# Reordering of the layer-0 prologue, the early layer-1 sums and the column-sum products in a raw-semaphore GNN kernel

A Trainium2 kernel in raw Bass, reviewed for correctness before it was run.

## The reference

~~~python
import numpy as np
import jax
import jax.numpy as jnp
def _softmax(x, axis=-1):
    return jax.nn.softmax(x, axis=axis)
def _gelu(x):
    return jax.nn.gelu(x, approximate=True)
def _silu(x):
    return jax.nn.silu(x)
def _sigmoid(x):
    return jax.nn.sigmoid(x)
def _layernorm(x, axis=-1, eps=1e-05):
    m = jnp.mean(x, axis=axis, keepdims=True)
    v = jnp.var(x, axis=axis, keepdims=True)
    return (x - m) / jnp.sqrt(v + eps)
def _scatter_add(tgt, idx, src, axis=0):
    return tgt.at[idx].add(src)
def _segment_sum(src, seg, n):
    return jax.ops.segment_sum(src, seg, n)
kernel_name = 'mk_adj_preln_d2_adj_r2_13f6dd'
def setup_inputs(seed: int=0):
    np.random.seed(seed)
    _w = jnp.asarray
    def _rec_inputs():
        import jax
        import jax.numpy as jnp
        _gk = jax.random.key(seed)
        x = 0.5 + 0.2887 * jax.random.normal(jax.random.fold_in(_gk, 1), (2048, 512), jnp.float32)
        _a = jax.random.bernoulli(jax.random.fold_in(_gk, 2), 0.0078125, (2048, 2048))
        _a = jnp.logical_or(_a, jnp.swapaxes(_a, -1, -2))
        _a = jnp.logical_or(_a, jnp.eye(2048, dtype=bool))
        _af = _a.astype(jnp.float32)
        _af = _af * jax.random.uniform(jax.random.fold_in(_gk, 3), (2048, 2048), jnp.float32, 0.05, 1)
        adj = _af
        return (x, adj)
    x, adj = _rec_inputs()
    def _L0_gnn_setup():
        import jax, jax.numpy as jnp
        import numpy as np
        NBITS = 4
        N_NODES = 4096
        IN_F = 512
        OUT_F = 512
        def _act_quant(x, alpha, b):
            n = float(2 ** b - 1)
            xd = x / alpha
            xc = jnp.minimum(xd, 1.0)
            xq = jnp.round(xc * n) / n
            return xq * alpha
        def _weight_quant(w, alpha, b):
            n = float(2 ** b - 1)
            wd = w / alpha
            wc = jnp.clip(wd, -1.0, 1.0)
            wq = jnp.round(jnp.abs(wc) * n) / n * jnp.sign(wc)
            return wq * alpha
        key = jax.random.key(seed)
        k1, k2, k3 = jax.random.split(key, 3)
        stdv = 1.0 / np.sqrt(OUT_F)
        inp = {'input': jax.random.uniform(k1, (N_NODES, IN_F), dtype=jnp.float32), 'adj': jax.random.uniform(k2, (N_NODES, N_NODES), dtype=jnp.float32), 'adj_scaling_factor': jnp.float32(2.0), 'weight': jax.random.uniform(k3, (IN_F, OUT_F), minval=-stdv, maxval=stdv, dtype=jnp.float32), 'wgt_alpha': jnp.float32(3.0), 'act_alpha': jnp.float32(1.0), 'act_alpha2': jnp.float32(1.0)}
        return inp
    _L0_gnn_all = _L0_gnn_setup()
    _L0_gnn_in = {k: v for k, v in _L0_gnn_all.items() if k in ('adj_scaling_factor', 'weight', 'wgt_alpha', 'act_alpha', 'act_alpha2')}
    del _L0_gnn_all
    def _L1_gnn_setup():
        import jax, jax.numpy as jnp
        import numpy as np
        N = 4096
        D = 512
        def adjacent_mat(adj):
            adj = adj + jnp.eye(adj.shape[0], dtype=adj.dtype)
            deg = jnp.sum(adj, axis=1)
            dinv = jnp.where(deg > 0, deg ** (-0.5), 0.0).astype(adj.dtype)
            return dinv[:, None] * adj * dinv[None, :]
        key = jax.random.key(seed)
        k1, k2 = jax.random.split(key)
        x = jax.random.normal(k1, (N, D), dtype=jnp.float32)
        Coefficient2 = 1e-08 * jnp.ones((N, N), dtype=jnp.float32)
        A = jax.random.uniform(k2, (N, N), dtype=jnp.float32)
        return {'x': x, 'Coefficient2': Coefficient2, 'A': A}
    _L1_gnn_all = _L1_gnn_setup()
    _L1_gnn_in = {k: v for k, v in _L1_gnn_all.items() if k in ()}
    del _L1_gnn_all
    return {'x': x, 'adj': adj, 'L0_gnn_adj_scaling_factor': _L0_gnn_in['adj_scaling_factor'], 'L0_gnn_weight': _L0_gnn_in['weight'], 'L0_gnn_wgt_alpha': _L0_gnn_in['wgt_alpha'], 'L0_gnn_act_alpha': _L0_gnn_in['act_alpha'], 'L0_gnn_act_alpha2': _L0_gnn_in['act_alpha2']}
def reference(x, adj, L0_gnn_adj_scaling_factor, L0_gnn_weight, L0_gnn_wgt_alpha, L0_gnn_act_alpha, L0_gnn_act_alpha2):
    import jax
    import jax.numpy as jnp
    def _L0_gnn_ref(input, adj, adj_scaling_factor, weight, wgt_alpha, act_alpha, act_alpha2):
        import jax, jax.numpy as jnp
        import numpy as np
        NBITS = 4
        N_NODES = 4096
        IN_F = 512
        OUT_F = 512
        def _act_quant(x, alpha, b):
            n = float(2 ** b - 1)
            xd = x / alpha
            xc = jnp.minimum(xd, 1.0)
            xq = jnp.round(xc * n) / n
            return xq * alpha
        def _weight_quant(w, alpha, b):
            n = float(2 ** b - 1)
            wd = w / alpha
            wc = jnp.clip(wd, -1.0, 1.0)
            wq = jnp.round(jnp.abs(wc) * n) / n * jnp.sign(wc)
            return wq * alpha
        bit = NBITS
        wb = bit - 1
        mean = jax.lax.stop_gradient(jnp.mean(weight))
        std = jax.lax.stop_gradient(jnp.std(weight, ddof=1))
        w_norm = (weight - mean) / std
        weight_q = _weight_quant(w_norm, wgt_alpha, wb)
        x = _act_quant(input, act_alpha, bit)
        wgt_delta = wgt_alpha / (2 ** (bit - 1) - 1)
        act_delta = act_alpha / (2 ** bit - 1)
        support = jnp.matmul(x / act_delta, weight_q / wgt_delta)
        support = support * act_delta * wgt_delta
        support = jax.nn.relu(support)
        support_q = _act_quant(support, act_alpha2, bit)
        support_delta = act_alpha2 / (2 ** bit - 1)
        output = jnp.matmul(adj / adj_scaling_factor, support_q / support_delta)
        return output * adj_scaling_factor * support_delta
    def _L1_gnn_ref(x, Coefficient2, A):
        import jax, jax.numpy as jnp
        import numpy as np
        N = 4096
        D = 512
        def adjacent_mat(adj):
            adj = adj + jnp.eye(adj.shape[0], dtype=adj.dtype)
            deg = jnp.sum(adj, axis=1)
            dinv = jnp.where(deg > 0, deg ** (-0.5), 0.0).astype(adj.dtype)
            return dinv[:, None] * adj * dinv[None, :]
        A_c = jax.lax.stop_gradient(A)
        adj = adjacent_mat((A_c + A_c.T) * 0.5)
        y = Coefficient2 @ adj
        y = y @ x
        return y
    h = jnp.maximum(_layernorm(x, axis=-1), 0.0)
    x = x + _L0_gnn_ref(h, adj, L0_gnn_adj_scaling_factor, L0_gnn_weight, L0_gnn_wgt_alpha, L0_gnn_act_alpha, L0_gnn_act_alpha2)
    h = jnp.maximum(_layernorm(x, axis=-1), 0.0)
    x = x + _L1_gnn_ref(h, adj, adj)
    return x
_drawn_inputs = setup_inputs
def setup_inputs(seed=0):
    import zlib
    import numpy as np
    out = dict(_drawn_inputs(seed))
    spreads = {}
    factors = {}
    for name, (base, spread) in spreads.items():
        noise = np.random.default_rng([zlib.crc32(name.encode()), seed]).standard_normal(out[name].shape)
        drawn = base * np.exp(spread * noise) if base else spread * noise
        out[name] = jnp.asarray(drawn.astype(out[name].dtype))
    for name, factor in factors.items():
        out[name] = (out[name] * factor).astype(out[name].dtype)
    return out
~~~

## The kernel before

This version passed the check below.

~~~python
import numpy as np
import concourse.bass as bass
from concourse import mybir
from contextlib import ExitStack
P = 128
N = 2048
D = 512
T = N // P
KD = D // P
W = N // 2
B = W // P
UNITS = 2 * T
PAIR = 2 * N
ACT_LEVELS = 2 ** 4 - 1
WGT_LEVELS = 2 ** 3 - 1
SA = 256.0
SG = 256.0
SZ = 32.0
GROUPS = (0, 2, 6, 10, T)
MAGIC = 1.5 * 2.0 ** 23
EPS = 1e-5
ACT_COPIES = 4
SPILL = 7
def gnn_kernel(nc, x, adj, adj_scale, weight, wgt_alpha, act_alpha, act_alpha2, out):
    f32, f16 = mybir.dt.float32, mybir.dt.float16
    ALU, ACT = mybir.AluOpType, mybir.ActivationFunctionType
    ds = bass.ds
    ctx = ExitStack()
    with ctx:
        def sb(name, cols, dt=f32):
            return ctx.enter_context(nc.sbuf_tensor(name, [P, cols], dt))
        def pb(name, cols, dt=f32):
            return ctx.enter_context(nc.psum_tensor(name, [P, cols], dt))
        def sem(name):
            return ctx.enter_context(nc.semaphore(name))
        z_dram = nc.dram_tensor("z_spill", [T - SPILL, P, 2 * D], f16, kind="Internal").ap()
        at = sb("at", T * PAIR, f16)
        feat = sb("feat", T * D)
        featp = feat[:, :].bitcast(f16)
        small = sb("small", T * D, f16)
        a_in = sb("a_in", 4 * W)
        split = sb("split", 2 * 2 * W, f16)
        tmp = sb("tmp", 2 * D)
        tmpp = tmp[:, :].bitcast(f16)
        ident = sb("ident", P, f16)
        mean_of = sb("mean_of", P)
        scal = sb("scal", 4)
        rec = sb("rec", 4)
        cst = sb("cst", 8)
        c_act, c_sup, c_out, c_wgt = cst[:, 0:1], cst[:, 1:2], cst[:, 2:3], cst[:, 3:4]
        pos_magic, b_wgt = cst[:, 4:5], cst[:, 5:6]
        st = sb("st", 8 * 6)
        mv = sb("mv", T * 2)
        mv3 = mv[:, :].rearrange("p (t two) -> p t two", two=2)
        agg = sb("agg", 2)
        pause = sb("pause", 1)
        mean = sb("mean", T)
        var = sb("var", 2 * T)
        inv = sb("inv", 2 * T)
        nt1 = sb("nt1", 2 * T)
        nt2 = sb("nt2", 2 * T)
        rowsum = sb("rowsum", UNITS)
        mask = sb("mask", T)
        rd = sb("rd", T)
        shift = sb("shift", T)
        cz = sb("cz", T)
        wstat = sb("wstat", 4)
        def late(tile, off, cols, dt):
            v = at[:, tile * PAIR + off:tile * PAIR + off + cols * (2 if dt == f32 else 1)]
            return v.bitcast(f32) if dt == f32 else v
        acc = late(15, 0, N, f32)
        w_raw = late(14, 0, KD * D, f32)
        w_int = late(13, 0, KD * D, f16)
        hq = [late(13, 2048 + 1024 * k, 2 * D, f16) for k in range(2)]
        xq = [late(12, 2048 * k, 2 * D, f32) for k in range(2)]
        sq = [late(11, 2048 * k, 2 * D, f32) for k in range(2)]
        hT = [late(10, 1024 * k, 2 * D, f16) for k in range(2)]
        ps_t = [pb(f"ps_t{k}", W, f16) for k in range(2)]
        ps_u = pb("ps_u", 2 * D)
        ps_uh = ps_u[:, :].bitcast(f16)
        ps_p = pb("ps_p", 2 * D)
        ps_m = pb("ps_m", D)
        ps_idle = pb("ps_idle", P)
        def t_bank(q, part):
            return ps_t[part][:, :] if q % 2 == 0 else ps_uh[:, part * W:(part + 1) * W]
        def sup_banks(m):
            return ps_u if m % 2 == 0 else ps_p
        scal_in = sem("scal_in")
        w_in = [sem("w_in0"), sem("w_in1")]
        x_in = [sem(f"x_in{n}") for n in range(T // 2)]
        a_arr = [sem(f"a_arr{k}") for k in range(4)]
        x1_stored = sem("x1_stored")
        z_stored = [sem("z_stored0"), sem("z_stored1")]
        z_back = [sem(f"z_back{k}") for k in range(T - SPILL)]
        x1_back = [sem("x1_back0"), sem("x1_back1")]
        out_stored = [sem("out_stored0"), sem("out_stored1")]
        consts = sem("consts")
        chain = sem("chain")
        cst_ready = sem("cst_ready")
        var_ready = sem("var_ready")
        sd_ready = sem("sd_ready")
        wst_ready = sem("wst_ready")
        wst_ps = sem("wst_ps")
        w_scaled = sem("w_scaled")
        w_ready = sem("w_ready")
        c_wgt_ready = sem("c_wgt_ready")
        shift_ready = sem("shift_ready")
        xn_ready = sem("xn_ready")
        xq_ready = sem("xq_ready")
        hq_ready = sem("hq_ready")
        hT_ps = sem("hT_ps")
        hT_ready = sem("hT_ready")
        hT_moved = sem("hT_moved")
        sup_ps = sem("sup_ps")
        sup_out = sem("sup_out")
        sup_clamped = sem("sup_clamped")
        sq_ready = sem("sq_ready")
        hi_ready = sem("hi_ready")
        lo_ready = sem("lo_ready")
        thi_ps = sem("thi_ps")
        tlo_ps = sem("tlo_ps")
        athi = sem("athi")
        atlo = sem("atlo")
        acc_done = sem("acc_done")
        col_ps = sem("col_ps")
        prod_done = sem("prod_done")
        prod_free = sem("prod_free")
        gt_ready = sem("gt_ready")
        ghi = sem("ghi")
        g_ready = sem("g_ready")
        sum_ready = sem("sum_ready")
        shi = sem("shi")
        slo = sem("slo")
        half_used = sem("half_used")
        zhi = sem("zhi")
        y_done = sem("y_done")
        block = ctx.enter_context(nc.Block())
        adj_cols = adj.rearrange("(j p) c -> p j c", p=P)
        x_tiles = x.rearrange("(t p) d -> p t d", p=P)
        out_tiles = out.rearrange("(t p) d -> p t d", p=P)
        feat3 = feat[:, :].rearrange("p (t d) -> p t d", d=D)
        def unit_in(k):
            return a_in[:, k * W:(k + 1) * W]
        def part(k, lo):
            return split[:, (2 * k + lo) * W:(2 * k + lo + 1) * W]
        def at_half(r, lo, h):
            return at[:, ds(r * PAIR + lo * N + h * W, W)]
        def at_block(r, lo, j):
            return at[:, ds(r * PAIR + lo * N + j * P, P)]
        def g_part(t, lo):
            return featp[:, ds(t * 2 * D + lo * D, D)]
        def z_part(j, lo):
            if j < SPILL:
                return small[:, (2 * j + lo) * D:(2 * j + lo + 1) * D]
            return g_part(j - SPILL, lo)
        @block.sync
        def _(sp):
            def load_x(n):
                sp.dma_start(feat3[:, 2 * n:2 * n + 2, :], x_tiles[:, 2 * n:2 * n + 2, :]).then_inc(x_in[n], 16)
            for h in range(2):
                sp.dma_start(w_raw[:, 2 * h * D:2 * (h + 1) * D].rearrange("p (k d) -> p k d", d=D),
                             weight.rearrange("(k p) d -> p k d", p=P)[:, 2 * h:2 * h + 2, :]).then_inc(w_in[h], 16)
            load_x(0)
            load_x(1)
            for n, v in enumerate((adj_scale, wgt_alpha, act_alpha, act_alpha2)):
                sp.dma_start(scal[:, n:n + 1], v.partition_broadcast(P)).then_inc(scal_in, 16)
            for n in range(2, T // 2):
                load_x(n)
            def rows(lot, k):
                sp.dma_start(unit_in(k), adj[ds((2 * lot + k // 2) * P, P), (k % 2) * W:(k % 2 + 1) * W])\
                  .then_inc(a_arr[k], 16)
            for k in range(4):
                rows(0, k)
            with sp.Fori(1, UNITS // 4) as lot:
                for k in range(4):
                    sp.wait_ge(hi_ready, 4 * lot + k - 3)
                    sp.wait_ge(lo_ready, 4 * lot + k - 3)
                    sp.wait_ge(acc_done, 4 * lot + k - 3)
                    rows(lot, k)
            def store_x1(n, t, k):
                sp.wait_ge(prod_free, 2 + t + k)
                if not (isinstance(n, int) and n == 0):
                    sp.wait_ge(x1_stored, 16 * n)
                sp.dma_start(out_tiles[:, ds(t, k), :], feat3[:, ds(t, k), :]).then_inc(x1_stored, 16)
            store_x1(0, 0, 4)
            store_x1(1, 4, 4)
            def columns(lot, k):
                sp.dma_start(unit_in(k).rearrange("p (j c) -> p j c", c=P),
                             adj_cols[:, (k % 2) * B:(k % 2 + 1) * B, ds((2 * lot + k // 2) * P, P)])\
                  .then_inc(a_arr[k], 16)
            for k in range(4):
                sp.wait_ge(hi_ready, UNITS - 3 + k)
                sp.wait_ge(lo_ready, UNITS - 3 + k)
                sp.wait_ge(acc_done, UNITS - 3 + k)
                columns(0, k)
            with sp.Fori(0, 4) as k:
                store_x1(k + 2, 2 * k + 8, 2)
            def spill(m, n):
                sp.wait_ge(prod_free, 18 + m + 1)
                sp.dma_start(z_dram[ds(m - SPILL, 1), :, :].rearrange("a p d -> p (a d)"),
                             tmpp[:, n * 2 * D:(n + 1) * 2 * D]).then_inc(z_stored[n], 16)
            def sum_lot(c, last, spills):
                for k in range(4):
                    if not last:
                        sp.wait_ge(slo, 4 * c + k + 1)
                        columns(c + 1, k)
                    if spills and k == 1:
                        spill(2 * c - 1, 1)
                if spills:
                    spill(2 * c, 0)
            with sp.Fori(0, 4) as c:
                sum_lot(c, False, False)
            with sp.Fori(4, 7) as c:
                sum_lot(c, False, True)
            sum_lot(7, True, True)
            spill(T - 1, 1)
            for k in range(T - SPILL):
                m = SPILL + k
                sp.wait_ge(half_used, UNITS - 1 if k < B else UNITS)
                sp.wait_ge(z_stored[m % 2], 16 * ((m - SPILL) // 2 + 1))
                sp.dma_start(featp[:, k * 2 * D:(k + 1) * 2 * D], z_dram[k]).then_inc(z_back[k], 16)
            def load_x1(t, n):
                sp.dma_start(a_in[:, n * D:(n + 1) * D], out[ds(t * P, P), :]).then_inc(x1_back[n], 16)
            def store_out(t, n):
                sp.wait_ge(prod_free, 34 + t + 1)
                sp.dma_start(out[ds(t * P, P), :], a_in[:, (2 + n) * D:(3 + n) * D]).then_inc(out_stored[n], 16)
            sp.wait_ge(slo, UNITS)
            sp.wait_ge(x1_stored, 16 * 6)
            for n in range(2):
                load_x1(n, n)
            with sp.Fori(0, T // 2 - 1) as c:
                for n in range(2):
                    store_out(2 * c + n, n)
                    load_x1(2 * c + n + 2, n)
            for n in range(2):
                store_out(T - 2 + n, n)
            for n in range(2):
                sp.wait_ge(out_stored[n], 16 * (T // 2))
        @block.gpsimd
        def _(pool):
            nc.gpsimd.memset(mean_of[:, :], 1.0 / P).then_inc(consts, 1)
            nc.gpsimd.memset(ident[:, :], 0.0).then_inc(consts, 1)
            pool.wait_ge(consts, 2)
            nc.gpsimd.affine_select(out=ident[:, :], in_=ident[:, :], compare_op=ALU.not_equal, fill=1.0,
                                    base=0, pattern=[[-1, P]], channel_multiplier=1).then_inc(consts, 1)
            def accumulate(lot, k, first):
                half = acc[:, (k % 2) * W:(k % 2 + 1) * W]
                pool.wait_ge(a_arr[k], 16 * (lot + 1))
                if first and k < 2:
                    nc.gpsimd.tensor_scalar(half, unit_in(k), 0.0, 1.0, ALU.add, ALU.mult).then_inc(acc_done, 1)
                else:
                    pool.wait_ge(acc_done, 4 * lot + k - 1)
                    nc.gpsimd.tensor_tensor(half, half, unit_in(k), ALU.add).then_inc(acc_done, 1)
            def rows_out(n):
                pool.wait_ge(xq_ready, n + 1)
                if n >= 2:
                    pool.wait_ge(hT_ps, n - 1)
                nc.gpsimd.tensor_scalar(hq[n % 2], xq[n % 2], -MAGIC, 1.0, ALU.add, ALU.mult).then_inc(hq_ready, 1)
            def support_out(m):
                pool.wait_ge(sup_clamped, m + 1)
                nc.gpsimd.tensor_scalar(small[:, 2 * m * D:2 * (m + 1) * D], sq[m % 2], -MAGIC, 1.0,
                                        ALU.add, ALU.mult).then_inc(sq_ready, 1)
            for n in range(T // 2):
                rows_out(n)
                if n >= 3:
                    support_out(n - 3)
            for k in range(2):
                accumulate(0, k, True)
            for m in range(T // 2 - 3, T // 2):
                support_out(m)
            for k in (2, 3):
                accumulate(0, k, True)
            with pool.Fori(1, UNITS // 4) as lot:
                for k in range(4):
                    accumulate(lot, k, False)
        @block.scalar
        def _(act):
            def root(n, a, b):
                act.wait_ge(var_ready, n)
                nc.scalar.activation(nt1[:, a:b] if isinstance(a, int) else nt1[:, ds(a, b)],
                                     var[:, a:b] if isinstance(a, int) else var[:, ds(a, b)],
                                     ACT.Sqrt).then_inc(sd_ready, 1)
            def hi_rows(u, q, lot):
                act.wait_ge(a_arr[q % 4], 16 * (lot + 1))
                if not (isinstance(u, int) and u < 2):
                    act.wait_ge(thi_ps, u - 1)
                    act.wait_ge(lo_ready, u - 1)
                nc.scalar.activation(part(q % 2, 0), unit_in(q % 4), ACT.Copy, scale=SA,
                                     accum_out=rowsum[:, ds(u, 1)]).then_inc(hi_ready, 1)
            def hi_columns(u, r, q):
                act.wait_ge(thi_ps, u + 1)
                nc.scalar.activation(at_half(r, 0, q % 2), t_bank(q, 0), ACT.Copy).then_inc(athi, 1)
            def normalise(n):
                if 2 * n in GROUPS:
                    act.wait_ge(shift_ready, GROUPS.index(2 * n) + 1)
                if n >= 2:
                    act.wait_ge(hq_ready, n - 1)
                for t in (2 * n, 2 * n + 1):
                    last = nc.scalar.activation(xq[n % 2][:, (t % 2) * D:(t % 2 + 1) * D], feat[:, t * D:(t + 1) * D],
                                                ACT.Relu, bias=shift[:, t:t + 1], scale=rd[:, t:t + 1])
                last.then_inc(xn_ready, 1)
            def copy_transposes(m):
                act.wait_ge(hT_ps, m + 1)
                if m >= 2:
                    act.wait_ge(sup_ps, m - 1)
                nc.scalar.activation(hT[m % 2], ps_t[m % 2][:, :], ACT.Copy).then_inc(hT_ready, 1)
            def scale_support(m):
                act.wait_ge(sup_ps, m + 1)
                if m >= 2:
                    act.wait_ge(sq_ready, m - 1)
                nc.scalar.activation(sq[m % 2], sup_banks(m)[:, :], ACT.Identity,
                                     bias=pos_magic, scale=c_sup).then_inc(sup_out, 1)
            def group_root(g):
                root(g + 1, GROUPS[g] + (g > 0), GROUPS[g + 1] + 1)
            group_root(0)
            normalise(0)
            act.wait_ge(c_wgt_ready, 1)
            for h in range(2):
                half = w_raw[:, 2 * h * D:2 * (h + 1) * D]
                nc.scalar.activation(half, half, ACT.Identity, bias=b_wgt, scale=c_wgt).then_inc(w_scaled, 1)
                if h == 0:
                    group_root(1)
            normalise(1)
            copy_transposes(0)
            normalise(2)
            scale_support(0)
            copy_transposes(1)
            group_root(2)
            for n in range(3, T // 2):
                if n <= ACT_COPIES:
                    scale_support(n - 2)
                normalise(n)
                if n <= ACT_COPIES:
                    copy_transposes(n - 1)
                else:
                    scale_support(n - 2)
                if n == 4:
                    group_root(3)
            hi_rows(0, 0, 0)
            hi_rows(1, 1, 0)
            scale_support(T // 2 - 2)
            hi_columns(0, 0, 0)
            scale_support(T // 2 - 1)
            with act.Fori(0, (UNITS - 4) // 4) as b:
                for q in range(4):
                    u = 4 * b + q + 2
                    hi_rows(u, q + 2, b + (q + 2) // 4)
                    hi_columns(u - 1, 2 * b + (q + 1) // 2, q + 1)
            for u in (UNITS - 2, UNITS - 1):
                hi_rows(u, u % 4, u // 4)
                if u == UNITS - 1:
                    act.wait_ge(col_ps, 1)
                hi_columns(u - 1, (u - 1) // 2, u - 1)
            hi_columns(UNITS - 1, T - 1, 1)
            root(5, 0, T + 8)
            def g_hi(first, stored, tiles):
                act.wait_ge(x1_stored, stored)
                for n in range(tiles):
                    act.wait_ge(gt_ready, first + n + 1)
                    nc.scalar.activation(g_part(first + n, 0), tmp[:, (n % 2) * D:(n % 2 + 1) * D],
                                         ACT.Relu).then_inc(ghi, 1)
            def sum_hi(c, k):
                v = 4 * c + k
                act.wait_ge(sum_ready, v + 1)
                if not (isinstance(c, int) and v < 2):
                    act.wait_ge(half_used, v - 1)
                nc.scalar.activation(part(k % 2, 0), unit_in(k), ACT.Copy).then_inc(shi, 1)
            g_hi(0, 16, 4)
            root(6, T + 8, T + 10)
            sum_hi(0, 0)
            sum_hi(0, 1)
            with act.Fori(1, 3) as k:
                g_hi(4 * k, 32 * k, 4)
                root(6 + k, 2 * k + T + 8, 2)
            g_hi(12, 80, 2)
            root(9, T + 14, T + 16)
            g_hi(14, 96, 2)
            def z_hi(m, k, spilled):
                act.wait_ge(half_used, 2 * m + 2)
                if spilled == 2:
                    act.wait_ge(z_stored[k], 8 * (m - SPILL - 1 + k))
                dst = tmpp[:, k * 2 * D:k * 2 * D + D] if spilled else small[:, ds(m * 2 * D, D)]
                nc.scalar.activation(dst, ps_p[:, k * D:(k + 1) * D], ACT.Copy,
                                     scale=cz[:, ds(m, 1)]).then_inc(zhi, 1)
            def act_sums(c, first, spilled):
                if not first:
                    sum_hi(c, 0)
                    sum_hi(c, 1)
                    z_hi(2 * c - 1, 1, spilled)
                sum_hi(c, 2)
                sum_hi(c, 3)
                z_hi(2 * c, 0, spilled)
            act_sums(0, True, 0)
            with act.Fori(1, 4) as c:
                act_sums(c, False, 0)
            act_sums(4, False, 1)
            with act.Fori(5, T // 2) as c:
                act_sums(c, False, 2)
            z_hi(T - 1, 1, 2)
        @block.vector
        def _(dve):
            count = [0]
            def link_at(base, ins, fill=None):
                ins.then_inc(chain, 1)
                if fill:
                    fill()
                dve.wait_ge(chain, base + 1)
                return base + 1
            def link(ins, fill=None):
                count[0] = link_at(count[0], ins, fill)
            def newton(n, a, w, base, fill=()):
                fill = list(fill) + [None] * (5 - len(fill))
                s = (lambda t: t[:, ds(a, w)])
                dve.wait_ge(sd_ready, n)
                base = link_at(base, nc.vector.reciprocal(s(inv), s(nt1)), fill[0])
                base = link_at(base, nc.vector.tensor_tensor(s(nt2), s(inv), s(inv), ALU.mult), fill[1])
                base = link_at(base, nc.vector.tensor_tensor(s(nt2), s(nt2), s(var), ALU.mult), fill[2])
                base = link_at(base, nc.vector.tensor_scalar(s(nt2), s(nt2), -0.5, 1.5, ALU.mult, ALU.add), fill[3])
                return link_at(base, nc.vector.tensor_tensor(s(inv), s(inv), s(nt2), ALU.mult), fill[4])
            nc.vector.memset(pos_magic, MAGIC).then_inc(prod_free, 2)
            def bn(t):
                if t % 2 == 0:
                    dve.wait_ge(x_in[t // 2], 16)
                return nc.vector.bn_stats(st[:, 24 + 6 * (t % 4):30 + 6 * (t % 4)], feat[:, t * D:(t + 1) * D])
            def aggr(n, fill=None):
                for t in (2 * n, 2 * n + 1):
                    last = nc.vector.bn_aggr(mv[:, 2 * t:2 * t + 2], st[:, 24 + 6 * (t % 4):30 + 6 * (t % 4)])
                link(last, fill)
            def group_var(a, b):
                nc.vector.tensor_scalar(var[:, a + 1:b + 1], mv3[:, a:b, 1], EPS, None, ALU.add).then_inc(var_ready, 1)
            def group_scale(n, a, b, fill=()):
                skip = 1 if a else 0
                count[0] = newton(n, a + skip, b - a + 1 - skip, count[0], fill[:5])
                link(nc.vector.tensor_scalar(rd[:, a:b], inv[:, a + 1:b + 1], c_act, None, ALU.mult),
                     fill[5] if len(fill) > 5 else None)
                nc.vector.scalar_tensor_tensor(shift[:, a:b], mv3[:, a:b, 0], -1.0, rd[:, a:b],
                                               ALU.mult, ALU.mult).then_inc(shift_ready, 1)
            def quantise(n):
                dve.wait_ge(xn_ready, n + 1)
                nc.vector.tensor_scalar(xq[n % 2], xq[n % 2], float(ACT_LEVELS), MAGIC, ALU.min, ALU.add)\
                  .then_inc(xq_ready, 1)
            def copy_transposes(m):
                dve.wait_ge(hT_ps, m + 1)
                dve.wait_ge(sup_ps, m - 1)
                nc.vector.tensor_copy(hT[m % 2], ps_t[m % 2][:, :]).then_inc(hT_moved, 1)
            def clip_support(m):
                dve.wait_ge(sup_out, m + 1)
                nc.vector.tensor_scalar(sq[m % 2], sq[m % 2], MAGIC, MAGIC + ACT_LEVELS, ALU.max, ALU.min)\
                  .then_inc(sup_clamped, 1)
            def round_weights(h):
                half = w_raw[:, 2 * h * D:2 * (h + 1) * D]
                dve.wait_ge(w_scaled, h + 1)
                return nc.vector.tensor_scalar(half, half, MAGIC, MAGIC + WGT_LEVELS, ALU.add, ALU.min)
            def weights_out(h):
                nc.vector.tensor_scalar(w_int[:, 2 * h * D:2 * (h + 1) * D], w_raw[:, 2 * h * D:2 * (h + 1) * D],
                                        MAGIC - WGT_LEVELS, -MAGIC, ALU.max, ALU.add).then_inc(w_ready, 1)
            for k in range(KD):
                if k % 2 == 0:
                    dve.wait_ge(w_in[k // 2], 16)
                last = nc.vector.bn_stats(st[:, 6 * k:6 * k + 6], w_raw[:, k * D:(k + 1) * D])
            link(last)
            nc.vector.bn_aggr(wstat[:, 0:2], st[:, 0:6 * KD]).then_inc(wst_ready, 1)
            bn(0)
            dve.wait_ge(wst_ready, 1)
            dve.wait_ge(wst_ps, 1)
            link(nc.vector.tensor_tensor(wstat[:, 2:3], wstat[:, 0:1], ps_m[:, 0:1], ALU.subtract))
            nc.vector.scalar_tensor_tensor(wstat[:, 3:4], wstat[:, 2:3], wstat[:, 2:3], wstat[:, 1:2],
                                           ALU.mult, ALU.add).then_inc(wst_ready, 1)
            link(bn(1))
            aggr(0)
            dve.wait_ge(wst_ps, 2)
            nc.vector.tensor_scalar(var[:, 0:1], ps_m[:, 1:2], float(D * D) / float(D * D - 1), None, ALU.mult)
            group_var(GROUPS[0], GROUPS[1])
            dve.wait_ge(scal_in, 64)
            link(nc.vector.reciprocal(rec[:, :], scal[:, :]), lambda: bn(2))
            def scales():
                nc.vector.tensor_scalar(c_act, rec[:, 2:3], float(ACT_LEVELS), None, ALU.mult)
                nc.vector.tensor_scalar(c_sup, scal[:, 2:3], scal[:, 1:2], 1.0 / WGT_LEVELS, ALU.mult, ALU.mult)
                nc.vector.tensor_scalar(c_out, rec[:, 0:1], scal[:, 0:1], scal[:, 3:4], ALU.mult, ALU.mult)
            def more_scales():
                nc.vector.tensor_scalar(c_sup, c_sup, rec[:, 3:4], None, ALU.mult)
                nc.vector.tensor_scalar(c_out, c_out, 1.0 / (ACT_LEVELS * SA), None, ALU.mult)
            def weights_scale():
                nc.vector.tensor_scalar(c_wgt, inv[:, 0:1], rec[:, 1:2], float(WGT_LEVELS), ALU.mult, ALU.mult)
            group_scale(1, GROUPS[0], GROUPS[1], [scales, None, more_scales, None, None, weights_scale])
            link(bn(3))
            nc.vector.tensor_scalar(b_wgt, ps_m[:, 0:1], c_wgt, -1.0, ALU.mult, ALU.mult).then_inc(c_wgt_ready, 1)
            aggr(1, lambda: bn(4))
            link(bn(5))
            aggr(2)
            group_var(GROUPS[1], GROUPS[2])
            quantise(0)
            group_scale(2, GROUPS[1], GROUPS[2])
            round_weights(0)
            link(round_weights(1))
            weights_out(0)
            weights_out(1)
            quantise(1)
            bn(6)
            link(bn(7))
            aggr(3, lambda: bn(8))
            quantise(2)
            link(bn(9))
            aggr(4)
            group_var(GROUPS[2], GROUPS[3])
            group_scale(3, GROUPS[2], GROUPS[3], [lambda: bn(10)])
            clip_support(0)
            link(bn(11))
            aggr(5, lambda: bn(12))
            quantise(3)
            link(bn(13))
            aggr(6, lambda: bn(14))
            clip_support(1)
            link(bn(15))
            aggr(7)
            group_var(GROUPS[3], GROUPS[4])
            quantise(4)
            group_scale(4, GROUPS[3], GROUPS[4])
            for n in range(ACT_COPIES + 1, T // 2):
                quantise(n)
                copy_transposes(n - 1)
                clip_support(n - 3)
            copy_transposes(T // 2 - 1)
            def lo_rows(u, q):
                dve.wait_ge(hi_ready, u + 1)
                if not (isinstance(u, int) and u < 2):
                    dve.wait_ge(tlo_ps, u - 1)
                nc.vector.scalar_tensor_tensor(part(q % 2, 1), unit_in(q % 4), SA, part(q % 2, 0),
                                               ALU.mult, ALU.subtract).then_inc(lo_ready, 1)
            def lo_columns(u, r, q):
                dve.wait_ge(tlo_ps, u + 1)
                nc.vector.tensor_copy(at_half(r, 1, q % 2), t_bank(q, 1)).then_inc(atlo, 1)
            def x1_tile(r, bank, base):
                dve.wait_ge(prod_done, r + 1)
                xr = feat[:, ds(r * D, D)]
                nc.vector.scalar_tensor_tensor(xr, bank, c_out, xr, ALU.mult, ALU.add).then_inc(prod_free, 1)
                dve.wait_ge(prod_free, r + 3)
                nc.vector.memset(pause[:, :], 0.0)
                base = link_at(base, nc.vector.bn_stats(st[:, 0:6], xr))
                nc.vector.memset(pause[:, :], 0.0)
                base = link_at(base, nc.vector.bn_aggr(agg[:, :], st[:, 0:6]))
                nc.vector.tensor_copy(mean[:, ds(r, 1)], agg[:, 0:1])
                return link_at(base, nc.vector.tensor_scalar(var[:, ds(T + r, 1)], agg[:, 1:2], EPS, None, ALU.add))
            PER_TILE = 3
            def dve_rows(b, base):
                for q in range(4):
                    u = 4 * b + q + 2
                    lo_rows(u, q + 2)
                    lo_columns(u - 1, 2 * b + (q + 1) // 2, q + 1)
                    if q == 1 and not isinstance(b, int):
                        x1_tile(b - 1, ps_p[:, ds(((b - 1) % 2) * D, D)], base)
            lo_rows(0, 0)
            clip_support(T // 2 - 3)
            lo_rows(1, 1)
            clip_support(T // 2 - 2)
            lo_columns(0, 0, 0)
            clip_support(T // 2 - 1)
            dve_rows(0, None)
            base = count[0]
            with dve.Fori(1, (UNITS - 4) // 4) as b:
                dve_rows(b, base + PER_TILE * (b - 1))
            count[0] = base + PER_TILE * ((UNITS - 4) // 4 - 1)
            for u in (UNITS - 2, UNITS - 1):
                lo_rows(u, u)
                if u == UNITS - 1:
                    dve.wait_ge(col_ps, 1)
                lo_columns(u - 1, (u - 1) // 2, u - 1)
                if u == UNITS - 2:
                    count[0] = x1_tile(T // 2 - 2, ps_p[:, 0:D], count[0])
            lo_columns(UNITS - 1, T - 1, 1)
            rs3 = rowsum[:, :].rearrange("p (t two) -> p t two", two=2)
            link(nc.vector.tensor_tensor(nt2[:, 0:T], rs3[:, :, 0], rs3[:, :, 1], ALU.add))
            link(nc.vector.tensor_scalar(nt2[:, 0:T], nt2[:, 0:T], 0.5 / SA, 1.0, ALU.mult, ALU.add))
            link(nc.vector.scalar_tensor_tensor(nt2[:, 0:T], ps_m[:, 8:8 + T], 0.5 * P, nt2[:, 0:T],
                                                ALU.mult, ALU.add))
            link(nc.vector.tensor_scalar(mask[:, :], nt2[:, 0:T], 0.0, None, ALU.is_gt))
            link(nc.vector.tensor_scalar(var[:, 0:T], nt2[:, 0:T], 1e-30, None, ALU.max))
            count[0] = x1_tile(T // 2 - 1, ps_p[:, D:2 * D], count[0])
            nc.vector.memset(pause[:, :], 0.0).then_inc(var_ready, 1)
            count[0] = newton(5, 0, T + 8, count[0])
            link(nc.vector.tensor_tensor(inv[:, 0:T], inv[:, 0:T], mask[:, :], ALU.mult))
            link(nc.vector.tensor_scalar(cz[:, :], inv[:, 0:T], 0.5 * SZ / (SA * SG), None, ALU.mult))
            link(nc.vector.scalar_tensor_tensor(rd[:, 0:8], inv[:, T:T + 8], SG, inv[:, 0:8], ALU.mult, ALU.mult))
            def g_tiles(first, tiles):
                for a in range(0, tiles, 2):
                    for n in range(2):
                        t = first + a + n
                        if not (isinstance(first, int) and t < 2):
                            dve.wait_ge(g_ready, t - 1)
                        nc.vector.tensor_scalar(tmp[:, n * D:(n + 1) * D], feat[:, ds(t * D, D)],
                                                mean[:, ds(t, 1)], rd[:, ds(t, 1)],
                                                ALU.subtract, ALU.mult).then_inc(gt_ready, 1)
                    for n in range(2):
                        t = first + a + n
                        dve.wait_ge(ghi, t + 1)
                        nc.vector.scalar_tensor_tensor(g_part(t, 1), tmp[:, n * D:(n + 1) * D], 0.0, g_part(t, 0),
                                                       ALU.max, ALU.subtract).then_inc(g_ready, 1)
            def x1_pair(k, base):
                r = 2 * k + 8
                for n in range(2):
                    base = x1_tile(r + n, ps_p[:, n * D:(n + 1) * D], base)
                nc.vector.memset(pause[:, :], 0.0).then_inc(var_ready, 1)
                base = newton(6 + k, T + r, 2, base)
                return link_at(base, nc.vector.scalar_tensor_tensor(
                    rd[:, ds(r, 2)], inv[:, ds(T + r, 2)], SG, inv[:, ds(r, 2)], ALU.mult, ALU.mult))
            PER_PAIR = 12
            def sum_unit(c, k, diag_half, base):
                i, h = 2 * c + k // 2, k % 2
                u = unit_in(k)
                dve.wait_ge(a_arr[k], 16 * (UNITS // 4 + c + 1))
                dve.wait_ge(athi, UNITS)
                base = link_at(base, nc.vector.scalar_tensor_tensor(u, u, SA, at_half(i, 0, h), ALU.mult, ALU.add))
                last = nc.vector.tensor_tensor(u, u, at_half(i, 1, h), ALU.add)
                if h == diag_half:
                    base = link_at(base, last)
                    diag = a_in[:, ds(k * W + (i - B * h) * P, P)]
                    last = nc.vector.scalar_tensor_tensor(diag, ident[:, :], 2 * SA, diag, ALU.mult, ALU.add)
                last.then_inc(sum_ready, 1)
                return base
            def sum_lo(c, k):
                dve.wait_ge(shi, 4 * c + k + 1)
                nc.vector.tensor_tensor(part(k % 2, 1), unit_in(k), part(k % 2, 0), ALU.subtract).then_inc(slo, 1)
            g_tiles(0, 4)
            base = x1_pair(0, count[0])
            assert base == count[0] + PER_PAIR
            dve.wait_ge(consts, 3)
            base = sum_unit(0, 0, 0, base)
            base = sum_unit(0, 1, 0, base)
            sum_lo(0, 0)
            sum_lo(0, 1)
            with dve.Fori(1, 3) as k:
                g_tiles(4 * k, 4)
                x1_pair(k, base + PER_PAIR * (k - 1))
            base = base + 2 * PER_PAIR
            g_tiles(12, 2)
            base = x1_pair(3, base)
            g_tiles(14, 2)
            def z_lo(m, k, spilled):
                dve.wait_ge(zhi, m + 1)
                if spilled:
                    hi, lo = tmpp[:, k * 2 * D:k * 2 * D + D], tmpp[:, k * 2 * D + D:(k + 1) * 2 * D]
                else:
                    hi, lo = small[:, ds(m * 2 * D, D)], small[:, ds(m * 2 * D + D, D)]
                nc.vector.scalar_tensor_tensor(lo, ps_p[:, k * D:(k + 1) * D], cz[:, ds(m, 1)], hi,
                                               ALU.mult, ALU.subtract).then_inc(prod_free, 1)
            def dve_sums(c, first, spilled, diag_half, base):
                if not first:
                    base = sum_unit(c, 0, diag_half, base)
                    base = sum_unit(c, 1, diag_half, base)
                    sum_lo(c, 0)
                base = sum_unit(c, 2, diag_half, base)
                if not first:
                    sum_lo(c, 1)
                    z_lo(2 * c - 1, 1, spilled)
                base = sum_unit(c, 3, diag_half, base)
                sum_lo(c, 2)
                sum_lo(c, 3)
                z_lo(2 * c, 0, spilled)
                return base
            PER_LOT = 6
            base = dve_sums(0, True, False, 0, base)
            with dve.Fori(1, 4) as c:
                dve_sums(c, False, False, 0, base + PER_LOT * (c - 1))
            base = base + 3 * PER_LOT
            with dve.Fori(4, T // 2) as c:
                dve_sums(c, False, True, 1, base + PER_LOT * (c - 4))
            z_lo(T - 1, 1, True)
            def out_tile(c, n):
                t = 2 * c + n
                dve.wait_ge(y_done, t + 1)
                dve.wait_ge(x1_back[n], 16 * (c + 1))
                if not (isinstance(c, int) and c == 0):
                    dve.wait_ge(out_stored[n], 16 * c)
                nc.vector.scalar_tensor_tensor(a_in[:, (2 + n) * D:(3 + n) * D], ps_p[:, n * D:(n + 1) * D],
                                               1.0 / (SA * SZ), a_in[:, n * D:(n + 1) * D],
                                               ALU.mult, ALU.add).then_inc(prod_free, 1)
            for n in range(2):
                out_tile(0, n)
            with dve.Fori(1, T // 2) as c:
                for n in range(2):
                    out_tile(c, n)
        @block.tensor
        def _(pe):
            pe.wait_ge(consts, 3)
            for n, col in enumerate((0, 3)):
                pe.wait_ge(wst_ready, n + 1)
                nc.tensor.matmul(ps_m[:, n:n + 1], mean_of[:, :], wstat[:, col:col + 1], start=True, stop=True)\
                  .then_inc(wst_ps, 1)
            def keep_warm(products):
                for _ in range(products):
                    nc.tensor.matmul(ps_idle[:, 0:P], mean_of[:, :], mean_of[:, :], start=True, stop=True)
            def wait_copied(m):
                if m < ACT_COPIES:
                    pe.wait_ge(hT_ready, m + 1)
                else:
                    pe.wait_ge(hT_moved, m - ACT_COPIES + 1)
            def support(m):
                wait_copied(m)
                if m >= 2:
                    pe.wait_ge(sup_out, m - 1)
                ps = sup_banks(m)
                for t in range(2):
                    for k in range(KD):
                        last = nc.tensor.matmul(ps[:, t * D:(t + 1) * D],
                                                hT[m % 2][:, (t * KD + k) * P:(t * KD + k + 1) * P],
                                                w_int[:, k * D:(k + 1) * D], start=(k == 0), stop=(k == KD - 1))
                last.then_inc(sup_ps, 1)
            def transpose_rows(n):
                pe.wait_ge(hq_ready, n + 1)
                if n >= 2:
                    wait_copied(n - 2)
                for k in range(2 * KD):
                    last = nc.tensor.transpose(ps_t[n % 2][:, k * P:(k + 1) * P], hq[n % 2][:, k * P:(k + 1) * P],
                                               ident[:, :])
                last.then_inc(hT_ps, 1)
            keep_warm(26)
            transpose_rows(0)
            keep_warm(8)
            pe.wait_ge(w_ready, 2)
            support(0)
            for n in (1, 2):
                transpose_rows(n)
                keep_warm(3)
                support(n)
                keep_warm(4)
            transpose_rows(3)
            keep_warm(4)
            for n in range(4, T // 2):
                transpose_rows(n)
                support(n - 1)
            def turn(u, q):
                for lo, ready, freed, done in ((0, hi_ready, athi, thi_ps), (1, lo_ready, atlo, tlo_ps)):
                    pe.wait_ge(ready, u + 1)
                    if not (isinstance(u, int) and u < 2):
                        pe.wait_ge(freed, u - 1)
                    for k in range(B):
                        last = nc.tensor.transpose(t_bank(q, lo)[:, k * P:(k + 1) * P],
                                                   part(q % 2, lo)[:, k * P:(k + 1) * P], ident[:, :])
                    last.then_inc(done, 1)
            wait_copied(T // 2 - 1)
            turn(0, 0)
            support(T // 2 - 1)
            pe.wait_ge(sup_out, T // 2 - 1)
            turn(1, 1)
            pe.wait_ge(sup_out, T // 2)
            pe.wait_ge(sq_ready, T // 2)
            def layer0(r, bank, js):
                if js[0] == 0:
                    pe.wait_ge(prod_free, r + 1)
                    pe.wait_ge(athi, 2 * r + 2)
                    pe.wait_ge(atlo, 2 * r + 2)
                for j in js:
                    for lo in range(2):
                        last = nc.tensor.matmul(bank, at_block(r, lo, j),
                                                small[:, j * D:(j + 1) * D],
                                                start=(j == 0 and lo == 0), stop=(j == T - 1 and lo == 1))
                if js[-1] == T - 1:
                    last.then_inc(prod_done, 1)
            with pe.Fori(0, (UNITS - 4) // 4) as b:
                for q in range(4):
                    turn(4 * b + q + 2, q)
                    layer0(b, ps_p[:, ds((b % 2) * D, D)], list(range(4 * q, 4 * q + 4)))
            turn(UNITS - 2, 0)
            layer0(T // 2 - 1, ps_p[:, D:2 * D], list(range(0, 8)))
            turn(UNITS - 1, 1)
            pe.wait_ge(acc_done, UNITS)
            for j in range(T):
                last = nc.tensor.matmul(ps_m[:, 8 + j:9 + j], acc[:, j * P:(j + 1) * P], mean_of[:, 0:1],
                                        start=True, stop=True)
            last.then_inc(col_ps, 1)
            layer0(T // 2 - 1, ps_p[:, D:2 * D], list(range(8, T)))
            with pe.Fori(T // 4, T // 2) as c:
                for k in range(2):
                    layer0(2 * c + k, ps_p[:, k * D:(k + 1) * D], list(range(T)))
            def second(c, k, first):
                v, i, n = 4 * c + k, 2 * c + k // 2, k // 2
                if k % 2 == 0:
                    pe.wait_ge(prod_free, T + 1 + i)
                pe.wait_ge(slo, v + 1)
                for b in range(B):
                    j = (k % 2) * B + b
                    if first:
                        pe.wait_ge(g_ready, j + 1)
                    for lo, g_lo in ((0, 0), (0, 1), (1, 0)):
                        last = nc.tensor.matmul(ps_p[:, n * D:(n + 1) * D], part(k % 2, lo)[:, b * P:(b + 1) * P],
                                                g_part(j, g_lo), start=(j == 0 and lo + g_lo == 0),
                                                stop=(j == T - 1 and lo == 1))
                last.then_inc(half_used, 1)
            for k in range(4):
                second(0, k, k < 2)
            with pe.Fori(1, T // 2) as c:
                for k in range(4):
                    second(c, k, False)
            def third(c, n, first):
                i = 2 * c + n
                pe.wait_ge(prod_free, 2 * T + 1 + i)
                for j in range(T):
                    if first and j >= SPILL:
                        pe.wait_ge(z_back[j - SPILL], 16)
                    for lo, z_lo in ((0, 0), (0, 1), (1, 0)):
                        last = nc.tensor.matmul(ps_p[:, n * D:(n + 1) * D], at_block(i, lo, j), z_part(j, z_lo),
                                                start=(j == 0 and lo + z_lo == 0), stop=(j == T - 1 and lo == 1))
                last.then_inc(y_done, 1)
            third(0, 0, True)
            third(0, 1, False)
            with pe.Fori(1, T // 2) as c:
                for n in range(2):
                    third(c, n, False)
_INS = ["x", "adj", "L0_gnn_adj_scaling_factor", "L0_gnn_weight", "L0_gnn_wgt_alpha", "L0_gnn_act_alpha",
        "L0_gnn_act_alpha2"]
def kernel(**inputs):
    import concourse.bacc as bacc
    from concourse.bass_utils import run_bass_kernel_spmd
    nc = bacc.Bacc("TRN2", target_bir_lowering=False, num_devices=1)
    arrays, args = {}, []
    for name in _INS:
        a = np.ascontiguousarray(inputs[name])
        if a.ndim == 0:
            a = a.reshape(1)
        arrays[f"in_{name}"] = a
        args.append(nc.dram_tensor(f"in_{name}", a.shape, mybir.dt.from_np(a.dtype), kind="ExternalInput").ap())
    args.append(nc.dram_tensor("out_0", (N, D), mybir.dt.float32, kind="ExternalOutput").ap())
    gnn_kernel(nc, *args)
    r = run_bass_kernel_spmd(nc, [arrays], core_ids=[0])
    return r.results[0]["out_0"]
~~~

## The change

The edit tightens the schedule of a five-engine kernel without changing its arithmetic. Weight rounding, batch statistics and quantisation move into the gaps of the Newton chains on the vector engine, and the scalar engine's prologue is unrolled to match. The first four layer-1 column sums are spread among the x1 pairs and g tiles, which become straight-line code instead of loops. On the tensor engine the wait for the quantised support moves into `layer0`, idle time is filled with `keep_warm(10)`, and the fp32 column-sum products are interleaved with the last half of product 7.

~~~diff
--- before.py
+++ after.py
@@ -325,18 +325,18 @@
             normalise(2)
             scale_support(0)
             copy_transposes(1)
             group_root(2)
-            for n in range(3, T // 2):
-                if n <= ACT_COPIES:
-                    scale_support(n - 2)
+            scale_support(1)
+            normalise(3)
+            copy_transposes(2)
+            normalise(4)
+            scale_support(2)
+            group_root(3)
+            copy_transposes(3)
+            for n in range(ACT_COPIES + 1, T // 2):
                 normalise(n)
-                if n <= ACT_COPIES:
-                    copy_transposes(n - 1)
-                else:
-                    scale_support(n - 2)
-                if n == 4:
-                    group_root(3)
+                scale_support(n - 2)
             hi_rows(0, 0, 0)
             hi_rows(1, 1, 0)
             scale_support(T // 2 - 2)
             hi_columns(0, 0, 0)
@@ -367,12 +367,13 @@
                 nc.scalar.activation(part(k % 2, 0), unit_in(k), ACT.Copy).then_inc(shi, 1)
             g_hi(0, 16, 4)
             root(6, T + 8, T + 10)
             sum_hi(0, 0)
+            g_hi(4, 32, 4)
+            root(7, T + 10, T + 12)
             sum_hi(0, 1)
-            with act.Fori(1, 3) as k:
-                g_hi(4 * k, 32 * k, 4)
-                root(6 + k, 2 * k + T + 8, 2)
+            g_hi(8, 64, 4)
+            root(8, T + 12, T + 14)
             g_hi(12, 80, 2)
             root(9, T + 14, T + 16)
             g_hi(14, 96, 2)
             def z_hi(m, k, spilled):
@@ -489,34 +490,30 @@
             link(bn(5))
             aggr(2)
             group_var(GROUPS[1], GROUPS[2])
             quantise(0)
-            group_scale(2, GROUPS[1], GROUPS[2])
-            round_weights(0)
-            link(round_weights(1))
+            group_scale(2, GROUPS[1], GROUPS[2], [lambda: round_weights(0), lambda: round_weights(1)])
             weights_out(0)
             weights_out(1)
-            quantise(1)
             bn(6)
             link(bn(7))
+            quantise(1)
             aggr(3, lambda: bn(8))
-            quantise(2)
             link(bn(9))
             aggr(4)
             group_var(GROUPS[2], GROUPS[3])
-            group_scale(3, GROUPS[2], GROUPS[3], [lambda: bn(10)])
+            quantise(2)
+            group_scale(3, GROUPS[2], GROUPS[3], [lambda: bn(10), None, lambda: bn(11)])
             clip_support(0)
-            link(bn(11))
             aggr(5, lambda: bn(12))
-            quantise(3)
             link(bn(13))
             aggr(6, lambda: bn(14))
-            clip_support(1)
+            quantise(3)
             link(bn(15))
             aggr(7)
             group_var(GROUPS[3], GROUPS[4])
-            quantise(4)
-            group_scale(4, GROUPS[3], GROUPS[4])
+            clip_support(1)
+            group_scale(4, GROUPS[3], GROUPS[4], [lambda: quantise(4)])
             for n in range(ACT_COPIES + 1, T // 2):
                 quantise(n)
                 copy_transposes(n - 1)
                 clip_support(n - 3)
@@ -594,17 +591,18 @@
                         t = first + a + n
                         dve.wait_ge(ghi, t + 1)
                         nc.vector.scalar_tensor_tensor(g_part(t, 1), tmp[:, n * D:(n + 1) * D], 0.0, g_part(t, 0),
                                                        ALU.max, ALU.subtract).then_inc(g_ready, 1)
-            def x1_pair(k, base):
+            def x1_pair(k, between=None):
                 r = 2 * k + 8
                 for n in range(2):
-                    base = x1_tile(r + n, ps_p[:, n * D:(n + 1) * D], base)
+                    count[0] = x1_tile(r + n, ps_p[:, n * D:(n + 1) * D], count[0])
+                    if n == 0 and between:
+                        between()
                 nc.vector.memset(pause[:, :], 0.0).then_inc(var_ready, 1)
-                base = newton(6 + k, T + r, 2, base)
-                return link_at(base, nc.vector.scalar_tensor_tensor(
-                    rd[:, ds(r, 2)], inv[:, ds(T + r, 2)], SG, inv[:, ds(r, 2)], ALU.mult, ALU.mult))
-            PER_PAIR = 12
+                count[0] = newton(6 + k, T + r, 2, count[0])
+                link(nc.vector.scalar_tensor_tensor(rd[:, r:r + 2], inv[:, T + r:T + r + 2], SG, inv[:, r:r + 2],
+                                                    ALU.mult, ALU.mult))
             def sum_unit(c, k, diag_half, base):
                 i, h = 2 * c + k // 2, k % 2
                 u = unit_in(k)
                 dve.wait_ge(a_arr[k], 16 * (UNITS // 4 + c + 1))
@@ -619,23 +617,28 @@
                 return base
             def sum_lo(c, k):
                 dve.wait_ge(shi, 4 * c + k + 1)
                 nc.vector.tensor_tensor(part(k % 2, 1), unit_in(k), part(k % 2, 0), ALU.subtract).then_inc(slo, 1)
+            def early_sum(k):
+                count[0] = sum_unit(0, k, 0, count[0])
+            def early_sums():
+                early_sum(2)
+                early_sum(3)
             g_tiles(0, 4)
-            base = x1_pair(0, count[0])
-            assert base == count[0] + PER_PAIR
+            x1_pair(0)
             dve.wait_ge(consts, 3)
-            base = sum_unit(0, 0, 0, base)
-            base = sum_unit(0, 1, 0, base)
+            early_sum(0)
+            g_tiles(4, 4)
+            x1_pair(1)
             sum_lo(0, 0)
+            early_sum(1)
             sum_lo(0, 1)
-            with dve.Fori(1, 3) as k:
-                g_tiles(4 * k, 4)
-                x1_pair(k, base + PER_PAIR * (k - 1))
-            base = base + 2 * PER_PAIR
+            g_tiles(8, 4)
+            x1_pair(2)
             g_tiles(12, 2)
-            base = x1_pair(3, base)
+            x1_pair(3, early_sums)
             g_tiles(14, 2)
+            base = count[0]
             def z_lo(m, k, spilled):
                 dve.wait_ge(zhi, m + 1)
                 if spilled:
                     hi, lo = tmpp[:, k * 2 * D:k * 2 * D + D], tmpp[:, k * 2 * D + D:(k + 1) * 2 * D]
@@ -647,13 +650,12 @@
                 if not first:
                     base = sum_unit(c, 0, diag_half, base)
                     base = sum_unit(c, 1, diag_half, base)
                     sum_lo(c, 0)
-                base = sum_unit(c, 2, diag_half, base)
-                if not first:
+                    base = sum_unit(c, 2, diag_half, base)
                     sum_lo(c, 1)
                     z_lo(2 * c - 1, 1, spilled)
-                base = sum_unit(c, 3, diag_half, base)
+                    base = sum_unit(c, 3, diag_half, base)
                 sum_lo(c, 2)
                 sum_lo(c, 3)
                 z_lo(2 * c, 0, spilled)
                 return base
@@ -741,12 +743,12 @@
             turn(0, 0)
             support(T // 2 - 1)
             pe.wait_ge(sup_out, T // 2 - 1)
             turn(1, 1)
-            pe.wait_ge(sup_out, T // 2)
-            pe.wait_ge(sq_ready, T // 2)
+            keep_warm(10)
             def layer0(r, bank, js):
                 if js[0] == 0:
+                    pe.wait_ge(sq_ready, T // 2)
                     pe.wait_ge(prod_free, r + 1)
                     pe.wait_ge(athi, 2 * r + 2)
                     pe.wait_ge(atlo, 2 * r + 2)
                 for j in js:
@@ -763,13 +765,15 @@
             turn(UNITS - 2, 0)
             layer0(T // 2 - 1, ps_p[:, D:2 * D], list(range(0, 8)))
             turn(UNITS - 1, 1)
             pe.wait_ge(acc_done, UNITS)
-            for j in range(T):
-                last = nc.tensor.matmul(ps_m[:, 8 + j:9 + j], acc[:, j * P:(j + 1) * P], mean_of[:, 0:1],
-                                        start=True, stop=True)
-            last.then_inc(col_ps, 1)
-            layer0(T // 2 - 1, ps_p[:, D:2 * D], list(range(8, T)))
+            for j in range(T // 2, T):
+                for k in (2 * j - T, 2 * j - T + 1):
+                    last = nc.tensor.matmul(ps_m[:, 8 + k:9 + k], acc[:, k * P:(k + 1) * P], mean_of[:, 0:1],
+                                            start=True, stop=True)
+                if j == T - 1:
+                    last.then_inc(col_ps, 1)
+                layer0(T // 2 - 1, ps_p[:, D:2 * D], [j])
             with pe.Fori(T // 4, T // 2) as c:
                 for k in range(2):
                     layer0(2 * c + k, ps_p[:, k * D:(k + 1) * D], list(range(T)))
             def second(c, k, first):
~~~

## The check

The check is the build for the chip, then a run in the instruction-level simulator with its race detector on. The run must end, and the outputs must be finite and agree with the reference within bounds. The ways it can end:

A. it passes
B. a data race: two accesses to the same memory (SBUF, PSUM or DRAM) that nothing orders, a PSUM bank conflict among them
C. a semaphore race: a wait that different increments can meet, or an increment or clear that is not ordered with a wait and can change what the wait sees
D. deadlock or hang: instructions wait on each other for ever, whether the build finds the cycle, the simulator stops, or the run times out
E. NaN or inf turns up in an output or on the way
F. wrong values: finite, but they differ from the reference by more than the check allows
G. a read of memory that was never written or still holds another tile's data, or an access out of bounds
H. the build refuses the kernel: no space, an operand or instruction that the hardware rules do not allow, or a check of the builder such as low-precision accumulation
I. the chip stops the program with an error

## The review, before the run

**Tensor-engine waits (riskiest).** `sup_out >= 8` is gone, and `sq_ready >= 8` now stands inside `layer0` under `js[0] == 0`.
- `turn(2, 0)` no longer has the `sup_out >= 8` wait ahead of it. It writes only `ps_t`, guarded by `athi`/`atlo >= 1`. Support 7 lies in `ps_p`.
- `ps_p` is first rewritten by `layer0(0)`, after `sq_ready >= 8`. That count needs `support_out(7)`, which waits `sup_clamped >= 8`. The clamp waits `sup_out >= 8`, so the dropped wait is implied.
- `small` is read only after the same wait. Slices with `js[0] > 0` follow it in PE order.
- No cycle: `scale_support(7)` needs `sup_ps >= 8` and `sq_ready >= 6`, and neither depends on `turn(2)`.
- `keep_warm(10)` writes only `ps_idle`, which no other engine touches.

**Column sums.** For j = 8..15 the pair `(2j-16, 2j-15)` covers 0..15 once.
- `last.then_inc(col_ps, 1)` uses the outer `last`, before `layer0` is called; `layer0` has its own local. `[15]` still raises `prod_done`.
- `ps_m` and `ps_p[:, D:2*D]` are different banks. By the Trainium skill's "PSUM — Partial Sum Buffer", a start clears only its own bank's bits, so the open sum in `ps_p` survives.
- `acc` in tile 15 is overwritten only after `col_ps`.

**Prologue order.**
- Vector: `quantise(1)` needs `xn_ready` 2, from `shift_ready` 2. `quantise(2)` needs `normalise(2)`, which needs `hq_ready` 1. `group_scale(3)` needs `group_root(2)`, which follows `normalise(2)` with only `scale_support(0)` and `copy_transposes(1)` between.
- Scalar: `normalise(4)` needs `hq_ready` 3, from `quantise(2)`. `scale_support(2)` needs `sq_ready` 1. That needs `rows_out(3)` and so `quantise(3)`, which waits only on `normalise(3)`, issued earlier.
- `group_scale(4)` needs `group_root(3)`, after `scale_support(2)`; the vector engine has passed `quantise(3)` by then. The `quantise(4)` fill needs `normalise(4)`, which precedes that root.

**Fills and same-engine hazards.** The Trainium skill's "VectorE: DVE Perf Modes" says the DRAIN does not make a same-engine read after write safe, so the moved fills that a later Vector instruction reads are checked for a later link.
- `round_weights(0)` and `(1)` are fills 0 and 1; the third Newton link covers both before `weights_out`. Their `w_scaled` waits of 1 and 2 are met without needing the vector engine's later work.
- `bn(11)` is fill 2, covered by the fourth link before `aggr(5)`. Slots 2 and 3 were read by the linked `aggr(3)`. `bn(12)`–`bn(15)` reuse slots whose readers are linked.

**Early sums.**
- Vector order is sum 0, g 4–7, pair 1, lo 0, sum 1, lo 1, g 8–11, pair 2, g 12–13, x1 14, sums 2 and 3, x1 15. Scalar order is hi 0, g 4–7, root 7, hi 1, g 8–11, root 8, g 12–13, root 9, g 14–15. No wait points at later work on the other engine.
- `sum_ready` counts 1, 2, 3, 4 in unit order. `dve_sums(0, True, …)` skips all sums, so none is done twice. `sum_hi(0, 2)` finds 3.
- Units 2 and 3 are loaded before the store loop. They are reloaded only after `slo` 3 and 4.
- Unrolled roots cover T+10..T+12 and T+12..T+14. `x1_stored` thresholds 32 and 64 equal the old `32 * k`, and tiles 8–11 are stored by 64.
- `second(0, 0)` waits `prod_free` 17, x1 tile 14, the last reader of bank 0. Bank 1 waits 18.

**Chain counts.** `x1_pair` and `early_sum` both advance `count[0]`, including through `between()`, and `base = count[0]` follows. A later lot makes 2+1+2+1 = 6 links, matching `PER_LOT`; the first lot now makes none and returns `base` unchanged.

**Storage and numerics.** Buffers and formulas are unchanged. PSUM stays at eight banks. Each sum still starts from loaded data and finished transposes.

**Least trust.** The moved `sq_ready` wait, because the argument above for bank safety of `ps_p` now takes a transitive path through three engines. That path closes.

Chances: A 92%, B 3%, C 1%, D 2%, E 0.3%, F 0.8%, G 0.3%, H 0.5%, I 0.1%.

Forecast: A.

## The result

The version passed the check.

## Which parts matter

Each of these was run through the same check:

- the change without its part at lines 329 to 338 (from `for n in range(3, T // 2):`) of the kernel before: passed the check
- the change without its part at lines 371 to 502 (from `sum_hi(0, 1)`) of the kernel before: failed with a data race ("RaceCondition: Single-core race (core 0) / WRITE(at) without proper synchronization with prior op READ(at) which is Pool instruction #11, but this WRITE is only synchronized with Pool instructions through #9. / Prior Instruction I-398 :  PL TensorScalarPtr wait:S[hT_ps]>=1 out=[dt.float16@at_set+55296:[[65536, 128], [1, 1024]]] in=[dt.float32@at_set+24576:[[32768, 128], [1, 1024]], -12582912, 1] op0=AluOpType.add reverse0=False op1=AluOpType.mult reverse1=False apply_transpose=False is_tensor_scalar_addr=False is_scalar_tensor_tensor=False is_tensor_tens")
- the change without its part at lines 745 to 771 (from `pe.wait_ge(sup_out, T // 2)`) of the kernel before: passed the check

## Why

The edit moves work without changing its inputs. Every moved operation still sits behind the waits its data needs.

**Reuse of `xq`.** Slot 0 is written by `normalise(2)` and by `quantise(2)`, which works in place. `rows_out(2)` reads it, and `normalise(4)` writes it next.
- The reader comes after the quantiser through `pool.wait_ge(xq_ready, n + 1)`.
- The next writer comes after the reader through `act.wait_ge(hq_ready, n - 1)`, which is 3 for n = 4.
- These counts assume that each `quantise(n)` runs once. In the new text it does.

The failing run shows what happens otherwise. The part left out ends at line 502, the deletion of the old `quantise(2)`. The new `quantise(2)`, placed after `group_var(GROUPS[2], GROUPS[3])`, stays. That kernel therefore runs `quantise(2)` twice on slot 0.

The reported reader is `rows_out(2)`. `wait:S[hT_ps]>=1` is `n - 1` for n = 2, and `at_set+24576` is `xq[0]`, since 12 × 4096 / 2 = 24576. Nothing orders the second `quantise(2)` after that read. Its latest tie to the Pool engine is `normalise(2)`, which waited for `hq_ready` 1, that is `rows_out(0)`. `rows_out(0)`, `(1)` and `(2)` follow one another directly in Pool code, which fits "#11" against "through #9" if separate waits are not counted. The printed message does not name the writer, so this identification is by reading.

**Order of the early sums.** The same left-out part also restores the old scalar order, against the new vector order.
- On the scalar engine, the old `sum_hi(0, 1)` stands before the loop that calls `g_hi(4 * k, 32 * k, 4)`.
- On the vector engine, `g_tiles(4, 4)` stands before `early_sum(1)`.
- `sum_hi(0, 1)` would wait for `sum_ready` 2 from `early_sum(1)`, while `g_tiles(4, 4)` would wait for `ghi` 5 from the later `g_hi`.

By reading, that is a cycle; the run reported the race first. The full change avoids the cycle because `g_hi(4, 32, 4)` stands before `sum_hi(0, 1)`.

**Fills in the Newton chain.** In `link_at` the fill is issued before the wait, but after the instruction that raises `chain`. The wait of that same link therefore does not cover the fill; a later wait has to.
- `round_weights(0)` and `(1)` are fills 0 and 1, so the third link covers both before `weights_out`.
- `bn(11)` is fill 2, so the fourth link covers it before `aggr(5)`.
- A rounding placed in the last fill would have had no later link inside `newton`.

**Chain counts.** `x1_pair` and `early_sum` advance `count[0]`, and `base = count[0]` follows the last of them. The first lot adds no links and later lots add six, which is `PER_LOT`. Leaving `base` at an older value would make the loop's waits pass too early.

**Tensor engine.** `pe.wait_ge(sq_ready, T // 2)` implies the dropped `sup_out` wait: `support_out(7)` waits for `sup_clamped` 8, and that clamp waits for `sup_out` 8. `ps_p` is therefore drained before `layer0(0)` writes it. The column sums write only `ps_m`, so their `start=True` leaves the open sum in `ps_p` alone. The run without this part passed, so both forms hold.

**Scalar prologue.** The run without its unrolled order also passed; the new vector order works with either.

**Not settled.** No run reverts the early sums alone, or the weight fills alone. The predicted cycle was not run by itself.

## On a chip

The pass does not show that the reordering or `keep_warm(10)` saves any time on a chip; no timing is shown. The Trainium skill's "VectorE: DVE Perf Modes" measured stale reads between unsynchronised neighbouring Vector instructions; no chip run of the moved `round_weights` and `bn` fills is shown.

## The review in hindsight

The forecast was right. One step behind it was following both engines' orders side by side: "No wait points at later work on the other engine." The failing run, which restores the old scalar order of the early sums, also contains the mismatch this step guards against, though that run stopped at a race first.

The `sq_ready` wait named under "Least trust" held: the full change passed with it, and the run without the tensor-engine part passed too. The failing run shows that the vector prologue's edits cannot be split at line 502: a part taken out there leaves two calls of `quantise(2)`. For the prologue the review checked what `quantise(1)` to `quantise(4)` wait for, but did not write down that each one occurs exactly once. It made that check for the early sums ("so none is done twice") and for the column sums. The new text does hold one call per n: 0 to 4 written out, with 4 as a fill, and 5 to 7 in the loop. The conclusion stands.

## What to carry to other kernels

When in-place operations move within a hand-synchronised schedule, count that each runs exactly once, and check that the buffer's next writer waits for the last reader. A leftover second copy can pass its own wait and still overwrite data that another engine is reading, as the failing run indicates. Put the new orders of every engine that exchanges semaphores side by side, since a reorder on one engine may need its match on the other. For work slipped between a signal and its wait, find the later wait that covers it.
